# Two-layer graph attention with sparse neighbour lists and a dense fallback

A Trainium2 kernel in raw Bass, and a series of changes to it. Each change is traced through the code, then its result is given.

The kernel handles N = 6144 nodes with D = 128 features as T = 48 tiles of 128 rows, worked in NB = 12 groups of four. The sync engine streams each adjacency tile in three thirds of 2048 columns (144 loads) through `ring`, the scalar engine turns each into `sign`, and the tensor engine folds it in PSUM so that the vector engine can extract up to 16 neighbours per row. GpSimd gathers neighbour features into `X` (for the last group into `X_late`) and, for the second layer, 131-word records from the DRAM `tables` into the three `E` buffers; `E0` first holds the input as `inp_sb`, and `arena` first holds `ring` and `sign`. Counting semaphores order the engines, and `Chain` makes an engine wait for its own previous instruction. If a capacity count exceeds `LIMIT`, `dense_path` recomputes everything.

## The inputs

The reference program's inputs, by name, type and shape:

~~~text
x: float32 [6144, 128]
adj: int32 [6144, 6144]
L0_gnn_input: float32 [6144, 128]
L0_gnn_weight: float32 [128, 128]
L1_gnn_W: float32 [128, 128]
L1_gnn_a: float32 [256, 1]
~~~

## The kernel

This version passes the check below. Parts that the changes do not touch are left out, as marked.

~~~python
import concourse.bass as bass
from concourse import mybir
import itertools
from contextlib import ExitStack
F32 = mybir.dt.float32
BF16 = mybir.dt.bfloat16
I32 = mybir.dt.int32
U32 = mybir.dt.uint32
U8 = mybir.dt.uint8
F8 = mybir.dt.float8e4
ALU = mybir.AluOpType
ACT = mybir.ActivationFunctionType
AX = mybir.AxisListType.X
P = 128
EPS = 1e-5
TEMPERATURE = 0.07
NEG_PAD = float(-2 ** 32 + 1)
NEG = -1000000000.0
THR = 0.0001
ALPHA = 0.2
RSQRT_SEED = float(0x5F3759DF)
LIMIT = 0
class Chain:
    def __init__(self, eng, sem):
        self.eng, self.sem, self.n = eng, sem, 0
    def __call__(self, ins):
        self.n += 1
        ins.then_inc(self.sem, 1)
        self.eng.wait_ge(self.sem, self.n)
    def step(self):
        self.n += 1
        self.eng.sem_inc(self.sem, 1)
        self.eng.wait_ge(self.sem, self.n)
    def reset(self):
        self.eng.sem_clear(self.sem)
        self.n = 0
# ... lines 37 to 44 left out
def dense_path(nc, x, adj, inp, w0, w1, a, out):
    N, D = x.shape
    T = N // P
    C = 512
    NC = N // C
    Q = C // P
# ... lines 51 to 54 left out
    with ExitStack() as ctx:
        def sb(name, shape, dt=F32):
            return ctx.enter_context(nc.sbuf_tensor("d_" + name, shape, dt))
        def sem(name):
            return ctx.enter_context(nc.semaphore("d_" + name))
# ... lines 60 to 94 left out
        def pb(name):
            return ctx.enter_context(nc.psum_tensor("d_" + name, [P, C], F32))
# ... lines 97 to 105 left out
            def _(sp):
                sp.dma_start(x_all[:], x_v).then_inc(loaded, 16)
                sp.dma_start(values[:], inp_v).then_inc(loaded, 16)
                sp.dma_start(w_sb[:, 0, :], w0).then_inc(loaded, 16)
                sp.dma_start(w_sb[:, 1, :], w1).then_inc(loaded, 16)
                sp.dma_start(a_sb[:], a_v, allow_slow_non_contiguous=True).then_inc(loaded, 16)
                sp.wait_ge(loaded, 80)
            @block.gpsimd
            def _(pool):
                pool.memset(ident[:], 0.0).then_inc(ident_z, 1)
                pool.memset(ones[:], 1.0).then_inc(ones_r, 1)
                pool.memset(zero_c[:], 0.0)
                pool.wait_ge(ident_z, 1)
                pool.affine_select(out=ident[:], in_=ident[:], compare_op=ALU.not_equal, fill=1.0, base=0,
                                   pattern=[[-1, P]], channel_multiplier=1).then_inc(ident_r, 1)
            @block.vector
            def _(dve):
                dve.wait_ge(loaded, 80)
                dve.wait_ge(ones_r, 1)
                nc.vector.tensor_scalar(a_dst_b[:], ones[:], a_sb[:, 1:2], None, ALU.mult).then_inc(bcast_r, 1)
            @block.scalar
            def _(act):
                act.wait_ge(ident_r, 1)
            @block.tensor
            def _(pe):
                pe.wait_ge(ident_r, 1)
        def layer_norm_relu(link, xt):
            link(nc.vector.bn_stats(stats[:], xt))
            link(nc.vector.bn_aggr(mv[:], stats[:]))
            link(nc.vector.tensor_scalar(mv[:, 1:2], mv[:, 1:2], EPS, None, ALU.add))
            rsqrt(nc, link, rstd[:], mv[:, 1:2], nt1[:], nt2[:])
            link(nc.vector.tensor_scalar(hid[:], xt, mv[:, 0:1], rstd[:], ALU.subtract, ALU.mult))
            return nc.vector.tensor_scalar(hid[:], hid[:], 0.0, None, ALU.max)
        with nc.Block() as block:
            key_loaded, key_turned, key_kept = sem("key_loaded"), sem("key_turned"), sem("key_kept")
            @block.sync
            def _(sp):
                sp.sem_inc(key_turned, 1)
                with sp.Fori(0, T) as t:
                    sp.wait_ge(key_turned, t + 1)
                    sp.dma_start(key_in[:], inp_v[:, t, :]).then_inc(key_loaded, 16)
            @block.tensor
            def _(pe):
                pe.wait_ge(ident_r, 1)
                pe.sem_inc(key_kept, 1)
                with pe.Fori(0, T) as t:
                    pe.wait_ge(key_loaded, t * 16 + 16)
                    pe.wait_ge(key_kept, t + 1)
                    nc.tensor.transpose(tp_ps[0][:, 0:P], key_in[:], ident[:]).then_inc(key_turned, 1)
            @block.scalar
            def _(act):
                with act.Fori(0, T) as t:
                    act.wait_ge(key_turned, t + 2)
                    nc.scalar.copy(keys_t[:, bass.ds(t * P, P)], tp_ps[0][:, 0:P]).then_inc(key_kept, 1)
        def attention(layer):
            def lsem(name):
                return sem(f"{name}{layer}")
# ... lines 163 to 170 left out
            with nc.Block() as block:
                @block.sync
                def _(sp):
                    sp.sem_inc(adj_used, 1)
                    with sp.Fori(0, T) as t:
                        sp.wait_ge(adj_used, t + 1)
                        sp.dma_start(adj_sb[:], adj[bass.ds(t * P, P), :]).then_inc(adj_loaded, 16)
                @block.gpsimd
                def _(pool):
# ... lines 180 to 249 left out
                def _(act):
                    with act.Fori(0, T) as t:
# ... lines 252 to 257 left out
                        nc.scalar.activation(scores[:], scores[:], ACT.Exp, bias=zero_c[:],
                                             scale=1.0 if layer else 1.0 / TEMPERATURE,
                                             accum_out=row_sum[:]).then_inc(exp_r, 1)
                        for c in range(NC):
                            act.wait_ge(turned, t * NC + (c + 1))
                            nc.scalar.copy(p_t[:, c % 2, :], tp_ps[c % 2][:]).then_inc(turned_kept, 1)
                        if layer:
                            act.wait_ge(z_r, t + 1)
                            nc.scalar.activation(zneg[:], zneg[:], ACT.Exp, bias=zero_c[:], scale=1.0).then_inc(e_r, 1)
                @block.tensor
                def _(pe):
                    def mix(c):
                        for q in range(Q):
                            k = c * Q + q
                            last = nc.tensor.matmul(out_ps[:, 0:D], p_t[:, c % 2, q * P:(q + 1) * P], values[:, k, :],
                                                    start=(k == 0), stop=(k == T - 1))
                        return last
                    pe.sem_inc(row_done, 1)
                    with pe.Fori(0, T) as t:
                        if layer == 0:
# ... lines 278 to 280 left out
                            nc.tensor.matmul(sm_ps[:, P:2 * P], w_sb[:, 0, :], hid_t[:],
                                             start=True, stop=True).then_inc(proj_r, 1)
                            pe.wait_ge(proj_kept, t + 1)
                            for c in range(NC):
                                if c >= 2:
                                    pe.wait_ge(score_used, t * NC + (c - 1))
                                nc.tensor.matmul(sc_ps[c % 2][:], proj_t[:], keys_t[:, c * C:(c + 1) * C],
                                                 start=True, stop=True).then_inc(score_r, 1)
                            pe.wait_ge(exp_r, t + 1)
                        else:
# ... lines 291 to 311 left out
        with nc.Block() as block:
# ... lines 313 to 323 left out
            def _(pe):
                pe.wait_ge(bcast_r, 1)
                pe.sem_inc(valid_kept, 1)
                with pe.Fori(0, T) as t:
# ... lines 328 to 331 left out
                    nc.tensor.matmul(tp_ps[1][:, P:2 * P], w_sb[:, 1, :], hid_t[:], start=True,
                                     stop=True).then_inc(both_r, 1)
                    pe.wait_ge(both_kept, 2 * t + 2)
                    pe.wait_ge(valid_kept, t + 1)
                    nc.tensor.matmul(sm_ps[:, 0:P], a_dst_b[:], proj_t[:], start=True, stop=True)
                    nc.tensor.matmul(out_ps[:, 0:P], ones[:], proj_t[:], start=True, stop=True)
                    nc.tensor.matmul(sm_ps[:, 2 * P:2 * P + 1], proj_t[:], a_sb[:, 0:1], start=True,
                                     stop=True).then_inc(parts_r, 1)
            @block.scalar
            def _(act):
                with act.Fori(0, T) as t:
# ... lines 343 to 347 left out
                    act.wait_ge(parts_r, t + 1)
                    nc.scalar.copy(keys_t[:, bass.ds(t * P, P)], sm_ps[:, 0:P]).then_inc(parts_kept, 1)
                    nc.scalar.copy(src_all[:, bass.ds(t, 1)], sm_ps[:, 2 * P:2 * P + 1]).then_inc(parts_kept, 1)
                    act.wait_ge(parts_kept, 2 * t + 2)
        attention(1)
# ... lines 353 to 355 left out
            def _(sp):
                sp.dma_start(out_v, x_all[:]).then_inc(stored, 16)
                sp.wait_ge(stored, 16)
def fast_path(nc, x, adj, inp, w0, w1, a, out, overflow):
    N, D = x.shape
    T = N // P
    B = 4
    SIZES = [B] * (T // B)
    PART = 16
    NB = len(SIZES)
    FROM = [sum(SIZES[:b]) for b in range(NB)]
    FOLD = 512
    BLOCKS = N // FOLD
    G = 3
    THIRD = N // G
    TB = THIRD // FOLD
    RING = 4
    QUARTERS = 4
    NKEY = QUARTERS * 8
    LEVELS = 3
    SLOTS = 16
    BG = B * G
    LW = 2 * SLOTS + 1
    LP = LW + 1
    FEW = 4
    REC = D + 3
    BIAS_E = 127
    FAR = 1e30
    KEY_BITS = 9
    SMALL = 448
    PIECES = 3
    RW = PIECES * SLOTS
    GAP = 512.0
    Q = 8
    NQ = T // Q
    QG = Q * G
    PK = 3 * PIECES + 1
    inp_v = inp.rearrange("(p t) d -> p t d", p=P)
    a_v = a.rearrange("(k d) o -> d (k o)", k=2)
    tables = [nc.dram_tensor(f"table{g}", [THIRD, REC], F32, kind="Internal").ap() for g in range(G)]
    def rows_of(tensor, b, start=0):
        t0, size = FROM[b] - start, SIZES[b]
        return tensor[t0 * P:(t0 + size) * P, :].rearrange("(p j) d -> p j d", j=size)
    def table_of(b):
        g = FROM[b] * P // THIRD
        return rows_of(tables[g], b, g * THIRD // P)
    def last_of(g):
        return max(b for b in range(NB) if FROM[b] * P < (g + 1) * THIRD)
    ctx = ExitStack()
    with ctx:
        def sb(name, shape, dt=F32):
            return ctx.enter_context(nc.sbuf_tensor(name, shape, dt))
        def sem(name):
            return ctx.enter_context(nc.semaphore(name))
        def bank(name):
            return ctx.enter_context(nc.psum_tensor(name, [P, 512], F32))
        x_all = sb("x_all", [P, T, D])
        E0 = sb("E0", [P, T, REC])
        arena = sb("arena", [P, 2 * T * REC])
        inp_sb = E0[:].rearrange("p t c -> p (t c)")[:, 0:T * D].rearrange("p (t d) -> p t d", d=D)
        ring = arena[:, 0:RING * THIRD].bitcast(I32).rearrange("p (r c) -> p r c", r=RING)
        sign = arena[:, RING * THIRD:RING * THIRD * 3 // 2].bitcast(BF16).rearrange("p (r c) -> p r c", r=RING)
        E = [E0[:]] + [arena[:, i * T * REC:(i + 1) * T * REC].rearrange("p (t c) -> p t c", c=REC) for i in range(2)]
        X_late = arena[:, T * REC:T * REC + BG * D].rearrange("p (e d) -> p e d", d=D)
        R_all = sb("R_all", [P, T * G, P], F8)
        RT_all = sb("RT_all", [P, T * G, P], F8)
        ohs_all = sb("ohs_all", [P, T * G, SLOTS], BF16)
        idx_all = sb("idx_all", [P, T * G], U32)
        idx_near = sb("idx_near", [P, T, G], U32)
        src_all = sb("src_all", [P, T])
        pen_all = sb("pen_all", [P, T, SLOTS], BF16)
        empty_all = sb("empty_all", [P, T])
        keys = sb("keys", [P, 2, B, QUARTERS, 8], I32)
        cand = sb("cand", [P, B, LEVELS, NKEY])
# ... lines 430 to 434 left out
        exp_i = sb("exp_i", [P, B * NKEY], I32)
        top_i = sb("top_i", [P, B * NKEY], I32)
        above = sb("above", [P, G, B, SLOTS])
        cum = sb("cum", [P, G + 1, B])
        deg = sb("deg", [P, B, G], BF16)
        over_rest = sb("over_rest", [P, B * NKEY])
        over_key = sb("over_key", [P, B * QUARTERS])
        over_list = sb("over_list", [P, B])
        over_end = sb("over_end", [P, BG])
        over = sb("over", [P, 4])
        over1 = sb("over1", [P, 1])
        below = sb("below", [P, BG, P], BF16)
        pick = sb("pick", [P, BG, 2, SLOTS])
        idx_f = sb("idx_f", [P, BG])
        spare_row = sb("spare_row", [P, B, G])
        no_edge = sb("no_edge", [P, BG])
        X = sb("X", [P, 2, BG, D])
        mean_w = sb("mean_w", [P, B, D])
        g_r = sb("g_r", [P, B, D])
        g3 = sb("g3", [P, PIECES, B, D], BF16)
        hx = sb("hx", [P, B, D])
        hx_t = sb("hx_t", [P, B, P])
        hid = sb("hid", [P, B, D])
        hid_t = sb("hid_t", [P, B, P])
        RTp = sb("RTp", [P, BG, P])
        s_e = sb("s_e", [P, 2, BG])
        s_w = sb("s_w", [P, BG])
# ... lines 462 to 507 left out
        K = [bank("K0"), bank("K1")]
        SA, SB = bank("SA"), bank("SB")
        G0, G1 = bank("G0"), bank("G1")
        W0, W1 = bank("W0"), bank("W1")
        def spread_bank(t):
            return [G0, G1, W0, G0][t]
        def one_hot_bank(k):
            return [G1, G0][k % 2]
# ... lines 516 to 542 left out
        def tiles(b):
            return bass.ds(FROM[b], SIZES[b])
        def edges(b):
            return bass.ds(FROM[b] * G, SIZES[b] * G)
        def wait(eng, s, value):
            if value > 0:
                eng.wait_ge(s, value)
        def x_of(b):
            return X_late if b == NB - 1 else X[:, b % 2]
        def att_of(b):
            return {NB - 2: K[1], NB - 1: K[0]}.get(b, W1)
        def small_of(b):
            return SA[:, SMALL:SMALL + 3 * SIZES[b]]
        def cols(bank_, b):
            return bank_[:, 0:SIZES[b] * D].rearrange("p (b m) -> p b m", m=D)
        def quads(bank_):
            return bank_[:].rearrange("p (b m) -> p b m", b=B)
        X_flat = X[:].rearrange("p q e d -> p (q e d)")
        def late(start):
            return X_flat[:, start:start + B * D].rearrange("p (b d) -> p b d", d=D)
# ... lines 563 to 579 left out
        RPARTS = [sum((SIZES[k] * G + 3) // 4 for k in range(b)) for b in range(NB + 1)]
        def parts_of(b):
            return RPARTS[b + 1] - RPARTS[b]
# ... lines 583 to 585 left out
        def halves(j):
            return [b for b in range(NB) if FROM[b] // B == j]
        def rows4(j):
            return bass.ds(j * B, B)
        def rows8(i):
            return bass.ds(i * Q, Q)
        def edges8(i):
            return bass.ds(i * QG, QG)
        with nc.Block() as block:
            @block.sync
            def _(sp):
                def store(b):
                    sp.wait_ge(rec_r, b + 1)
                    sp.dma_start(table_of(b), hs[:, b % 2, 0:SIZES[b], :]).then_inc(table_stored[b % 2], 16)
                for n in range(NB):
                    for u in range(SIZES[n]):
                        for third in range(G):
                            load = (FROM[n] + u) * G + third
                            wait(sp, signed, load - RING + 1)
                            sp.dma_start(ring[:, load % RING, :],
                                         rows_of(adj, n)[:, u, third * THIRD:(third + 1) * THIRD]
                                         ).then_inc(adj_loaded[load % RING], 16)
                            if load == RING - 1:
                                sp.dma_start(w_sb[:, 0, :], w0).then_inc(w_loaded, 16)
                                sp.dma_start(w_sb[:, 1, :], w1).then_inc(w_loaded, 16)
                                sp.dma_start(a_sb[:, 0:2], a_v, allow_slow_non_contiguous=True).then_inc(w_loaded, 16)
                                full = (NB - 2) * B
                                sp.dma_start(x_all[:, 0:full, :].rearrange("p (b j) d -> p b j d", j=B),
# ... lines 614 to 625 left out
                def own(j):
                    for b in halves(j):
                        at = FROM[b] - j * B
                        sp.dma_start(hs[:, j % 2, at:at + SIZES[b], :], table_of(b)).then_inc(h2_r[j % 2], 16)
                own(0)
                own(1)
# ... lines 632 to 640 left out
            def _(pool):
# ... lines 642 to 650 left out
                link(pool.memset(key_one[0:1, :], 1.0))
                link(pool.memset(key_one[32:33, :], 1.0))
                link(pool.memset(key_add[0:1, :], float(FOLD // 2 << BLOCKS)))
                pool.iota(key_add[32:33, :], pattern=[[1, FOLD]], base=-(FOLD // 2), channel_multiplier=0,
                          allow_small_or_imprecise_dtypes=True).then_inc(key_const, 1)
                pool.wait_ge(key_const, 1)
                pool.memset(ident[:], 0.0)
                pool.memset(tri_lt[:], 1.0)
                pool.memset(tri_le[:], 1.0)
                pool.memset(ones[:], 1.0)
                pool.memset(a_sb[:, 2:3], 1.0)
                pool.memset(cum[:, G, :], 0.0)
                pool.memset(hs[:], 0.0)
                pool.memset(step_of[:], 0.0)
                link(pool.memset(zero_c[:], 0.0))
                pool.affine_select(out=ident[:], in_=ident[:], compare_op=ALU.not_equal, fill=1.0, base=0,
                                   pattern=[[-1, P]], channel_multiplier=1)
                link(pool.affine_select(out=step_of[:], in_=step_of[:], compare_op=ALU.not_equal, fill=1.0, base=0,
                                        pattern=[[-1, P]], channel_multiplier=1))
                pool.affine_select(out=step_of[:], in_=step_of[:], compare_op=ALU.not_equal, fill=-1.0, base=1,
                                   pattern=[[-1, P]], channel_multiplier=1)
                pool.affine_select(out=tri_lt[:], in_=tri_lt[:], compare_op=ALU.is_gt, fill=0.0, base=0,
                                   pattern=[[1, P]], channel_multiplier=-1)
                pool.affine_select(out=tri_le[:], in_=tri_le[:], compare_op=ALU.is_ge, fill=0.0, base=0,
                                   pattern=[[1, P]], channel_multiplier=-1)
                pool.iota(iota_b[:], pattern=[[1, P]], base=0, channel_multiplier=0,
                          allow_small_or_imprecise_dtypes=True)
                pool.iota(spare_row[:], pattern=[[1, B], [THIRD, G]], base=1, channel_multiplier=15,
                          allow_small_or_imprecise_dtypes=True)
                pool.iota(slot_of[:], pattern=[[0, BG], [-1, SLOTS]], base=0, channel_multiplier=1,
                          allow_small_or_imprecise_dtypes=True).then_inc(pool_const, 1)
                pool.wait_ge(pool_const, 1)
                link.reset()
                def neighbours(b, first, last):
                    pool.wait_ge(idx_r, b + 1)
                    if b < NB - 1:
                        wait(pool, att_r, b - 1)
                    for e in range(first, last):
                        at = FROM[b] * G + e
                        pool.indirect_dma_start(
                            out=x_of(b)[:, e, :], out_offset=None, in_=inp,
                            in_offset=bass.IndirectOffsetOnAxis(ap=idx_all[:, at:at + 1], axis=0)
                        ).then_inc(X_r[b], 16)
                def scale_mean(b):
                    if b == 0:
                        pool.wait_ge(mean_kept, 1)
                    pool.wait_ge(empty_r, b + 1)
                    size = SIZES[b]
                    link(pool.tensor_tensor(mean_w[:, 0:size], mean_b[:].unsqueeze(1).broadcast_to([P, size, D]),
                                            empty_all[:, tiles(b)].unsqueeze(2).broadcast_to([P, size, D]), ALU.mult))
                def add_mean(b):
                    pool.wait_ge(hx_r, b + 1)
                    pool.tensor_tensor(x_all[:, tiles(b), :], x_all[:, tiles(b), :], mean_w[:, 0:SIZES[b]], ALU.add
                                       ).then_inc(mean_added, 1)
                    pool.wait_ge(mean_added, b + 1)
                def pause():
                    for _ in range(2):
                        link(pool.memset(mean_w[:], 0.0))
                def records(g, first, last):
                    for t in range(first, last):
                        pool.indirect_dma_start(
                            out=E[g][:, t, :], out_offset=None, in_=tables[g],
                            in_offset=bass.IndirectOffsetOnAxis(ap=idx_near[:, t, g:g + 1], axis=0)
                        ).then_inc(E_r[g][t // Q], 16)
                        if t % FEW == FEW - 1:
                            pause()
                def third_stored(g):
                    for q in range(2):
                        pool.wait_ge(table_stored[q], 16 * len(range(q, last_of(g) + 1, 2)))
                EARLY = 8
                for n in range(1, NB):
                    neighbours(n - 1, 0, BG // 2)
                    if n >= 2:
                        scale_mean(n - 2)
                        add_mean(n - 2)
                    neighbours(n - 1, BG // 2, BG)
                    if n == EARLY:
                        pool.wait_ge(inp_summed, 1)
                        third_stored(0)
                    if n >= EARLY:
                        for k in range(3):
                            first = 12 * (n - EARLY) + 4 * k
                            if first + 4 <= FROM[n]:
                                pool.wait_ge(folded, min((FROM[n] + SIZES[n]) * G + 2 * k + 2, T * G))
                                records(0, first, first + 4)
                pool.wait_ge(folded, T * G)
                scale_mean(NB - 2)
                add_mean(NB - 2)
                third_stored(1)
                records(1, 0, 2 * Q)
                neighbours(NB - 1, 0, BG // 2)
                scale_mean(NB - 1)
                add_mean(NB - 1)
                neighbours(NB - 1, BG // 2, BG)
                records(1, 2 * Q, 5 * Q)
                records(0, FROM[NB - 1], T)
                third_stored(2)
                records(2, 0, 2 * Q)
                records(1, 5 * Q, T)
                records(2, 2 * Q, T)
            @block.scalar
            def _(act):
                link = Chain(act, act_chain)
                act.wait_ge(key_const, 1)
                def convert(n, c):
                    load = FROM[n] * G + c
                    act.wait_ge(adj_loaded[load % RING], (load // RING + 1) * 16)
                    wait(act, folded, load - RING + 1)
                    nc.scalar.activation(sign[:, load % RING, :], ring[:, load % RING, :], ACT.Sign, bias=half_c[:],
                                         scale=1.0).then_inc(signed, 1)
                def hidden_x(b):
                    act.wait_ge(ln_x_r, (FROM[b] + SIZES[b] - 1) // PART + 1)
                    wait(act, hx_turned, b)
                    for t in range(SIZES[b]):
                        tile = FROM[b] + t
                        last = nc.scalar.activation(hx[:, t, :], x_all[:, tile, :], ACT.Relu,
                                                    bias=shift_x[:, tile:tile + 1], scale=rstd_x[:, tile:tile + 1])
                    last.then_inc(hx_r, 1)
                def keep_turned_x(b):
                    act.wait_ge(hx_turned, b + 1)
                    wait(act, g_made, b)
                    nc.scalar.copy(hx_t[:, 0:SIZES[b]], cols(W0, b)).then_inc(hx_kept, 1)
                def keep_high(b):
                    act.wait_ge(g_made, b + 1)
                    wait(act, spread_r, FROM[b])
                    nc.scalar.copy(g3[:, 0, 0:SIZES[b]], cols(W0, b)).then_inc(g_high, 1)
                def keep_R(b):
                    for i in range(0, SIZES[b] * G, 4):
                        width = min(4, SIZES[b] * G - i)
                        act.wait_ge(R_made, RPARTS[b] + i // 4 + 1)
                        nc.scalar.copy(R_all[:, bass.ds(FROM[b] * G + i, width), :],
                                       one_hot_bank(i // 4)[:, 0:width * P].rearrange("p (e r) -> p e r", r=P),
                                       saturate=False).then_inc(R_r, 1)
                def keep_RT(b):
                    for i in range(0, SIZES[b] * G, 4):
                        width = min(4, SIZES[b] * G - i)
                        act.wait_ge(RT_made, RPARTS[b] + i // 4 + 1)
                        nc.scalar.copy(RT_all[:, bass.ds(FROM[b] * G + i, width), :],
                                       one_hot_bank(parts_of(b) + i // 4)[:, 0:width * P].rearrange("p (e r) -> p e r", r=P),
                                       saturate=False).then_inc(RT_r, 1)
                def keep_h(b):
                    act.wait_ge(h_r, b + 1)
                    wait(act, table_stored[b % 2], 16 * (b // 2))
                    nc.scalar.copy(hs[:, b % 2, 0:SIZES[b], 0:D], cols(W1, b)).then_inc(h_kept, 1)
                def exponent(b):
                    act.wait_ge(centred, b + 1)
                    nc.scalar.activation(ex[:, 0:SIZES[b]], sc[:, 0:SIZES[b]], ACT.Exp, bias=zero_c[:],
                                         scale=1.0 / TEMPERATURE).then_inc(ex_r, 1)
                def exponent_of_edges(b):
                    act.wait_ge(d_r, b + 1)
                    nc.scalar.activation(x_e[:, 0:SIZES[b] * G], d_e[:, 0:SIZES[b] * G], ACT.Exp, bias=zero_c[:],
                                         scale=1.0 / TEMPERATURE).then_inc(exp_e_r, 1)
                def hidden(b):
                    act.wait_ge(ln_r, b + 1)
                    wait(act, hid_turned, b)
                    for t in range(SIZES[b]):
                        last = nc.scalar.activation(hid[:, t, :], x_all[:, FROM[b] + t, :], ACT.Relu,
                                                    bias=shift[:, t:t + 1], scale=rstd[:, t:t + 1])
                    last.then_inc(hid_r, 1)
                def keep_turned(b):
                    act.wait_ge(hid_turned, b + 1)
                    wait(act, h_r, b)
                    nc.scalar.copy(hid_t[:, 0:SIZES[b]], cols(W1, b)).then_inc(hid_kept, 1)
# ... lines 814 to 816 left out
                    def more(count):
                        for c in itertools.islice(loads, count):
                            convert(n, c)
# ... lines 820 to 852 left out
                def elu_parts(j):
                    act.wait_ge(z_r, j + 1)
                    link(nc.scalar.activation(zr[j % 2], z[j % 2], ACT.Relu, bias=zero_c[:], scale=-1.0))
                    nc.scalar.activation(zr[j % 2], zr[j % 2], ACT.Exp, bias=zero_c[:], scale=-1.0).then_inc(e_r, 1)
                def exponent2(i):
                    act.wait_ge(cen2, i + 1)
                    nc.scalar.activation(ex2, sc2, ACT.Exp, bias=zero_c[:], scale=1.0).then_inc(ex2_r, 1)
                def exponent2_of_edges(i):
                    act.wait_ge(d2_r, i + 1)
                    nc.scalar.activation(x2_e, u_e.rearrange("p t g -> p (t g)"), ACT.Exp, bias=zero_c[:],
                                         scale=1.0).then_inc(exp2_e_r, 1)
                for i in range(NQ + 2):
                    if 0 <= i - 1 < NQ:
# ... lines 866 to 873 left out
            def _(dve):
# ... lines 875 to 925 left out
                def spread_lists(b):
                    q, size = b % 2, SIZES[b]
                    ts(pen_all[:, tiles(b), :], above[:, 0, 0:size], -1.0, FAR, ALU.add, ALU.mult)
                    tt(over_list[:, 0:size], over_list[:, 0:size], lists[:, 0:size, SLOTS - 1], ALU.max)
                    ts(empty_all[:, tiles(b)], cum[:, 0, 0:size], 0.0, None, ALU.is_equal).then_inc(empty_r, 1)
                    per_third = lists[:, 0:size].unsqueeze(2).broadcast_to([P, size, G, SLOTS])
                    link(copy(lists3[:, q, 0:size, :, 0:SLOTS], per_third))
                    link(tt(lists3[:, q, 0:size, :, SLOTS:2 * SLOTS], per_third, lists3[:, q, 0:size, :, 0:SLOTS],
                            ALU.subtract))
                def ends_of_rows(b):
                    q, size = b % 2, SIZES[b]
                    n_e = size * G
                    dve.wait_ge(pref_r, b + 1)
                    tt(below[:, 0:n_e], iota_b[:].unsqueeze(1).broadcast_to([P, n_e, P]),
                       SA[:, BG:BG + n_e].unsqueeze(2).broadcast_to([P, n_e, P]), ALU.is_lt).then_inc(below_r, 1)
                    tt(lists3[:, q, 0:size, :, 2 * SLOTS].rearrange("p b g -> p g b"),
                       SA[:, 0:n_e].rearrange("p (b g) -> p g b", g=G), cum[:, 1:G + 1, 0:size], ALU.subtract)
                    tt(over_end[:, 0:n_e], over_end[:, 0:n_e], SA[:, BG:BG + n_e], ALU.max).then_inc(lists3_r, 1)
                def columns_of_edges(b):
                    size = SIZES[b]
                    n_e = size * G
                    dve.wait_ge(lists_r, b + 1)
                    led = SA[:, 0:n_e * LW].rearrange("p (e c) -> p e c", c=LW)
                    link(tt(ohs_all[:, edges(b), :], slot_of[:, 0:n_e],
                            led[:, :, 2 * SLOTS:2 * SLOTS + 1].broadcast_to([P, n_e, SLOTS]), ALU.is_equal))
                    tt(pick[:, 0:n_e], ohs_all[:, edges(b), :].unsqueeze(2).broadcast_to([P, n_e, 2, SLOTS]),
                       led[:, :, 0:2 * SLOTS].rearrange("p e (c s) -> p e c s", c=2), ALU.mult).then_inc(lists_kept, 1)
                    dve.wait_ge(lists_kept, b + 1)
                    link(nc.vector.reduce_sum(idx_f[:, 0:n_e], pick[:, 0:n_e].rearrange("p e c s -> p e (c s)"), AX))
                    link(stt(no_edge[:, 0:n_e], idx_f[:, 0:n_e], 0.0,
                             spare_row[:, 0:size].rearrange("p b g -> p (b g)"), ALU.is_equal, ALU.mult))
                    link(tt(idx_f[:, 0:n_e], idx_f[:, 0:n_e], no_edge[:, 0:n_e], ALU.add))
                    ts(idx_all[:, edges(b)], idx_f[:, 0:n_e], -1.0, None, ALU.add)
                    for g in range(G):
                        last = ts(idx_near[:, tiles(b), g], idx_f[:, 0:n_e].rearrange("p (b g) -> p b g", g=G)[:, :, g],
                                  float(g * THIRD + 1), float(-g * THIRD - 1), ALU.max, ALU.add)
                    last.then_inc(idx_r, 1)
                def record(b):
                    q, size = b % 2, SIZES[b]
                    dve.wait_ge(h_r, b + 1)
                    part = small_of(b).rearrange("p (b c) -> p b c", c=3)
                    copy(src_all[:, tiles(b)], part[:, :, 0])
                    link(ts(cap[:, 0:size], part[:, :, 2], 0.0, 2 * FAR, ALU.not_equal, ALU.mult))
                    dve.wait_ge(h_kept, b + 1)
                    dst = hs[:, q, 0:size, D + 2]
                    pieces = hs_b[:, q, 0:size]
                    link(stt(dst, cap[:, 0:size], -FAR, part[:, :, 1], ALU.add, ALU.min))
                    link(copy(pieces[:, :, 2 * D], dst))
                    link(tt(dst_w[:, 0:size], dst, pieces[:, :, 2 * D], ALU.subtract))
                    link(copy(pieces[:, :, 2 * D + 1], dst_w[:, 0:size]))
                    tt(pieces[:, :, 2 * D + 2], dst_w[:, 0:size], pieces[:, :, 2 * D + 1], ALU.subtract).then_inc(rec_r, 1)
                def score(b):
                    n_e = SIZES[b] * G
                    dve.wait_ge(X_r[b], n_e * 16)
                    for t in range(SIZES[b]):
                        dve.wait_ge(spread_r, FROM[b] + t + 1)
                        for e in range(t * G, (t + 1) * G):
                            g = e - t * G
                            prod = spread_bank(t)[:, g * P:(g + 1) * P]
                            last = stt(prod, prod, 1.0, x_of(b)[:, e, :], ALU.mult, ALU.mult,
                                       accum_out=s_e[:, b % 2, e:e + 1])
                        last.then_inc(spread_used, 1)
                def pieces_of_scores(b):
                    n_e = SIZES[b] * G
                    s, parts = s_e[:, b % 2, 0:n_e], s3[:, 0:n_e]
                    dve.wait_ge(spread_used, FROM[b] + SIZES[b])
                    link(copy(parts[:, :, 0], s))
                    link(tt(s_w[:, 0:n_e], s, parts[:, :, 0], ALU.subtract))
                    link(copy(parts[:, :, 1], s_w[:, 0:n_e]))
                    link(tt(parts[:, :, 2], s_w[:, 0:n_e], parts[:, :, 1], ALU.subtract))
                    tt(pick3[:, 0:n_e], ohs_all[:, edges(b), :].unsqueeze(2).broadcast_to([P, n_e, PIECES, SLOTS]),
                       parts.unsqueeze(3).broadcast_to([P, n_e, PIECES, SLOTS]), ALU.mult).then_inc(so_r, 1)
                def split_g(b):
                    size = SIZES[b]
                    dve.wait_ge(g_high, b + 1)
                    link(tt(g_r[:, 0:size], cols(W0, b), g3[:, 0, 0:size], ALU.subtract))
                    link(copy(g3[:, 1, 0:size], g_r[:, 0:size]))
                    tt(g3[:, 2, 0:size], g_r[:, 0:size], g3[:, 1, 0:size], ALU.subtract).then_inc(g3_r, 1)
                def centre(b):
# ... lines 1005 to 1009 left out
                    link(nc.vector.reduce_max(top, score_, AX))
                    tt(score_, score_, mi[:, 0:size, 0:1].broadcast_to([P, size, SLOTS]), ALU.subtract).then_inc(centred, 1)
                def normalise(b):
                    size = SIZES[b]
# ... lines 1014 to 1021 left out
                def differences(b):
                    n_e = SIZES[b] * G
                    dve.wait_ge(pe_r, b + 1)
                    link(nc.vector.reduce_sum(
                        mie[:, 0:n_e], SB[:, B * RW:B * RW + n_e * 2 * PIECES].rearrange("p (e c k) -> p e k c", c=PIECES, k=2),
                        AX))
                    tt(d_e[:, 0:n_e], s_e[:, b % 2, 0:n_e], mie[:, 0:n_e, 0], ALU.subtract).then_inc(d_r, 1)
                def shares(b):
                    n_e = SIZES[b] * G
# ... lines 1031 to 1035 left out
                def rsqrt_of(rstd_, var_, half_, newton_):
                    link(ts(rstd_.bitcast(I32), var_.bitcast(I32), -0.5, RSQRT_SEED, ALU.mult, ALU.add))
                    for _ in range(3):
                        link(tt(newton_, rstd_, rstd_, ALU.mult))
                        link(tt(newton_, newton_, half_, ALU.mult))
                        link(stt(rstd_, newton_, 1.5, rstd_, ALU.add, ALU.mult))
                def norms_of_x(k):
# ... lines 1043 to 1051 left out
                    rsqrt_of(rstd_x[:, part], var_x[:], half_x[:], newton_x[:])
                    stt(shift_x[:, part], mv_x[:, :, 0], -1.0, rstd_x[:, part], ALU.mult, ALU.mult).then_inc(ln_x_r, 1)
                def add_attention(b):
                    dve.wait_ge(mean_added, b + 1)
# ... lines 1056 to 1063 left out
                def norms(b):
                    ts(var[:], mv[:, :, 1], EPS, None, ALU.add)
                    link(ts(half_var[:], mv[:, :, 1], EPS, -0.5, ALU.add, ALU.mult))
                    wait(dve, hid_r, b)
                    rsqrt_of(rstd[:], var[:], half_var[:], newton[:])
                    stt(shift[:], mv[:, :, 0], -1.0, rstd[:], ALU.mult, ALU.mult).then_inc(ln_r, 1)
                for n in range(NB + 5):
                    b1, b2, b3, b4 = n - 1, n - 2, n - 3, n - 4
# ... lines 1072 to 1113 left out
                    if n == 0:
                        dve.wait_ge(inp_loaded, 16)
                        nc.vector.reduce_sum(inp_sum[:], inp_sb.rearrange("p t d -> p d t"), AX).then_inc(inp_summed, 1)
                    if 0 <= b2 < NB:
                        differences(b2)
# ... lines 1119 to 1127 left out
                link(ts(over[:, 3:4], over[:, 3:4], float(P), None, ALU.is_gt))
                nc.vector.reduce_sum(over1[:], over[:], AX).then_inc(over_r, 1)
                dve.wait_ge(over_sum, 1)
                copy(overflow[0:1, 0:1], SB[0:1, 511:512])
# ... lines 1132 to 1140 left out
                def centre2(i):
# ... lines 1142 to 1148 left out
                    link(nc.vector.reduce_max(pk[:, :, 1], sc2, AX))
                    tt(sc2, sc2, pk[:, :, 1:2].broadcast_to([P, Q, SLOTS]), ALU.subtract).then_inc(cen2, 1)
                    nc.vector.reduce_sum(nval, vm2, AX)
                def norm2(i):
# ... lines 1153 to 1161 left out
                def spread_shares(i):
                    return S3[i % 2][:, 0:QG * PK].rearrange("p (e k) -> p e k", k=PK)
                def differences2(i):
# ... lines 1165 to 1172 left out
                    link(tt(u_e, u_e, m[:, :, :, 1], ALU.subtract))
                    ts(u_e, u_e, 0.0, None, ALU.min).then_inc(d2_r, 1)
                def weights2(i):
                    dve.wait_ge(exp2_e_r, i + 1)
                    link(tt(w_e, x2_e, m3[:, :, 2], ALU.mult))
                    link(stt(w_e, w_e, THR, w_e, ALU.is_ge, ALU.mult))
                    link(tt(w_e, w_e, spread_shares(i)[:, :, PK - 1], ALU.mult))
                def shares2(j):
                    wait(dve, att2_r, j - 1)
                    e = bass.ds(j * BG, BG)
                    w = w_e[:, (j % 2) * BG:(j % 2 + 1) * BG]
                    tt(RTp2[j % 2], RT_all[:, e, :], w.unsqueeze(2).broadcast_to([P, BG, P]), ALU.mult).then_inc(RTp2_r, 1)
                def add_own(j):
                    dve.wait_ge(att2_r, j + 1)
                    dve.wait_ge(h2_r[j % 2], 16 * sum(len(halves(k)) for k in range(j % 2, j + 1, 2)))
                    tt(z[j % 2], quads(att2[j % 4]), h2[j % 2], ALU.add).then_inc(z_r, 1)
                def result(j):
                    dve.wait_ge(z_r, j + 1)
                    link(stt(x_all[:, rows4(j), :], z[j % 2], 0.0, x_all[:, rows4(j), :], ALU.max, ALU.add))
                    dve.wait_ge(e_r, j + 1)
                    stt(x_all[:, rows4(j), :], zr[j % 2], -1.0, x_all[:, rows4(j), :], ALU.add, ALU.add).then_inc(out_r, 1)
                for i in range(NQ + 2):
                    e1, e2 = 0 <= i - 1 < NQ, 0 <= i - 2
# ... lines 1196 to 1317 left out
                def project_hx(b):
                    pe.wait_ge(hx_kept, b + 1)
                    for t in range(SIZES[b]):
                        last = mm(W0[:, t * D:(t + 1) * D], hx_t[:, t, :], w_sb[:, 0, :], start=True, stop=True)
                    last.then_inc(g_made, 1)
                def turn_hid(b):
                    pe.wait_ge(hid_r, b + 1)
                    wait(pe, h_kept, b)
                    for t in range(SIZES[b]):
                        last = tr(W1[:, t * P:(t + 1) * P], hid[:, t, :], ident[:])
                    last.then_inc(hid_turned, 1)
# ... lines 1329 to 1339 left out
                    def more(count):
                        for c in itertools.islice(loads, count):
                            fold(n, c)
# ... lines 1343 to 1422 left out
def build(nc, *args):
    with nc.sbuf_tensor("overflow", [P, 1], I32) as overflow:
        fast_path(nc, *args, overflow)
        overflowed = nc.values_load(overflow[0:1, 0:1], min_val=0, max_val=4 * P)
        with nc.If(overflowed > LIMIT):
            dense_path(nc, *args)
        nc.end_ifs()
INPUTS = ["x", "adj", "L0_gnn_input", "L0_gnn_weight", "L1_gnn_W", "L1_gnn_a"]
def kernel(**inputs):
# ... lines 1432 to 1436 left out
    for name in INPUTS:
        array = np.ascontiguousarray(inputs[name])
        arrays["in_" + name] = array
        args.append(nc.dram_tensor("in_" + name, array.shape, mybir.dt.from_np(array.dtype), kind="ExternalInput").ap())
    out = nc.dram_tensor("out_x", arrays["in_x"].shape, F32, kind="ExternalOutput").ap()
# ... lines 1442 to 1445 left out
~~~

## The check

Each version is built for the chip and then run in the instruction-level simulator with its race detector on. The run must end, and the outputs must be finite and agree with the reference within bounds. A version can fail by a data race (a PSUM bank conflict among them), a semaphore race, a deadlock, NaN or inf, wrong values, a read of memory that it has not written, or a refusal by the build. The simulator fills memory that was never written with NaN and refuses most reads of bytes that still belong to an earlier tile.

## Change 1, to the kernel above

~~~diff
--- before.py
+++ after.py
@@ -369,7 +369,7 @@
     G = 3
     THIRD = N // G
     TB = THIRD // FOLD
-    RING = 4
+    RING = 5
     QUARTERS = 4
     NKEY = QUARTERS * 8
     LEVELS = 3
@@ -411,10 +411,11 @@
             return ctx.enter_context(nc.psum_tensor(name, [P, 512], F32))
         x_all = sb("x_all", [P, T, D])
         E0 = sb("E0", [P, T, REC])
-        arena = sb("arena", [P, 2 * T * REC])
+        arena = sb("arena", [P, max(2 * T * REC, RING * THIRD * 5 // 4)])
         inp_sb = E0[:].rearrange("p t c -> p (t c)")[:, 0:T * D].rearrange("p (t d) -> p t d", d=D)
-        ring = arena[:, 0:RING * THIRD].bitcast(I32).rearrange("p (r c) -> p r c", r=RING)
-        sign = arena[:, RING * THIRD:RING * THIRD * 3 // 2].bitcast(BF16).rearrange("p (r c) -> p r c", r=RING)
+        at_sign = RING * THIRD
+        ring = arena[:, 0:at_sign].bitcast(I32).rearrange("p (r c) -> p r c", r=RING)
+        sign = arena[:, at_sign:RING * THIRD * 5 // 4].bitcast(F8).rearrange("p (r c) -> p r c", r=RING)
         E = [E0[:]] + [arena[:, i * T * REC:(i + 1) * T * REC].rearrange("p (t c) -> p t c", c=REC) for i in range(2)]
         X_late = arena[:, T * REC:T * REC + BG * D].rearrange("p (e d) -> p e d", d=D)
         R_all = sb("R_all", [P, T * G, P], F8)
@@ -757,7 +758,7 @@
                     act.wait_ge(adj_loaded[load % RING], (load // RING + 1) * 16)
                     wait(act, folded, load - RING + 1)
                     nc.scalar.activation(sign[:, load % RING, :], ring[:, load % RING, :], ACT.Sign, bias=half_c[:],
-                                         scale=1.0).then_inc(signed, 1)
+                                         scale=1.0, saturate=False).then_inc(signed, 1)
                 def hidden_x(b):
                     act.wait_ge(ln_x_r, (FROM[b] + SIZES[b] - 1) // PART + 1)
                     wait(act, hx_turned, b)
~~~

The change deepens the adjacency ring from four slots to five, stores the `sign` tiles as `F8` instead of `BF16`, and sizes `arena` to the larger of its two uses. Two things are to be checked: whether the `F8` `sign` tiles carry exact values that the matmuls in `fold` accept, and whether `signed`, `folded` and `adj_loaded` keep every reuse of a five-slot `ring` ordered.

`convert` writes `sign` with `ACT.Sign`, which yields only -1, 0 and 1. `F8` holds all three exactly, and `saturate=False` has nothing to clip. The view spans 5 * 2048 / 4 = 2560 words, which `bitcast` turns into 10240 one-byte elements, five slots of 2048, so the indexing is unchanged. The Trainium skill, "TensorE: Matmul & The Clock Gate", says that fp8 without DoubleRow passes one element per cell per cycle, like bf16, with FP32 accumulation. The folded sums stay the same.

Load L uses slot L % 5. SP waits for `signed` at L - 4, so load L - 5 has been read out of `ring`. ACT waits for `adj_loaded[load % RING]` at (L // 5 + 1) * 16, the slot's full count, and for `folded` at L - 4, so the old `sign` slot is consumed. Both thresholds are one lower than with four slots, so no wait is harder to meet.

`arena` becomes max(12576, 12800) words, and `sign` ends exactly there. `E[1]`, `E[2]` and `X_late` are filled only after `pool.wait_ge(folded, T * G)`, all 144 folds.

Verdict: it passes the check.

Result: the version passed the check.

## Change 2, on top of change 1

~~~diff
--- before.py
+++ after.py
@@ -369,7 +369,7 @@
     G = 3
     THIRD = N // G
     TB = THIRD // FOLD
-    RING = 5
+    RING = 4
     QUARTERS = 4
     NKEY = QUARTERS * 8
     LEVELS = 3
~~~

The change sets `RING` back to four and keeps the `F8` form of `sign` and the computed size of `arena`. Two things are to be checked: whether the waits on `signed`, `folded` and `adj_loaded` protect each slot of `ring` and `sign` at the new depth, and whether the views `ring`, `sign`, `E` and `X_late` stay inside `arena` and share its bytes only in safe order.

Load L now uses slot L % 4. `wait(sp, signed, load - RING + 1)` asks for L - 3 conversions, so load L - 4 has left `ring` before SP refills the slot. ACT waits for `adj_loaded[load % RING]` at (L // 4 + 1) * 16; only one load per slot is in flight, so that count means all its bytes landed. ACT also waits for `folded` at L - 3, so the fold of load L - 4 has read the `sign` slot. Each reuse wait points at an older load, and loads 0 to 3 need none of the reuse waits, so no circle forms.

`ring` takes words 0 to 8191 and `sign` 8192 to 10239. `arena` has max(12576, 10240) = 12576 words, and `E[2]` ends at 2 * 48 * 131 = 12576. `X_late` spans 6288 to 7823. Every gather into these views follows `pool.wait_ge(folded, T * G)`, when all 144 loads are folded. `E[2]` overlays `X_late`, but `records(2, 0, 2 * Q)` follows `third_stored(2)`, which waits for the stored record of group 11, computed from the rows in `X_late`.

Verdict: it passes the check.

Result: the version passed the check.

## Change 3, to the kernel above

~~~diff
--- before.py
+++ after.py
@@ -979,11 +979,9 @@
                     dve.wait_ge(X_r[b], n_e * 16)
                     for t in range(SIZES[b]):
                         dve.wait_ge(spread_r, FROM[b] + t + 1)
-                        for e in range(t * G, (t + 1) * G):
-                            g = e - t * G
-                            prod = spread_bank(t)[:, g * P:(g + 1) * P]
-                            last = stt(prod, prod, 1.0, x_of(b)[:, e, :], ALU.mult, ALU.mult,
-                                       accum_out=s_e[:, b % 2, e:e + 1])
+                        prod = spread_bank(t)[:, 0:G * P].rearrange("p (g d) -> p g d", g=G)
+                        link(tt(prod, prod, x_of(b)[:, t * G:(t + 1) * G, :], ALU.mult))
+                        last = nc.vector.reduce_sum(s_e[:, b % 2, t * G:(t + 1) * G], prod, AX)
                         last.then_inc(spread_used, 1)
                 def pieces_of_scores(b):
                     n_e = SIZES[b] * G
~~~

The change replaces three fused multiply-and-accumulate instructions per tile in `score` with one product over all three edges, written in place in PSUM, and one `reduce_sum` into `s_e`. Two things are to be checked: whether the `link` between product and sum orders the read of `prod` after its write, and whether `spread_used` is raised only once the bank from `spread_bank` is free for reuse.

The product stands inside `link(...)`. `Chain.__call__` attaches `then_inc` to it and makes DVE wait for the new count, so `reduce_sum` starts only after all 384 products have been written. Product and sum use one view `prod` of shape [128, 3, 128], 384 of the bank's 512 fp32 columns. The product takes `prod` from PSUM and `x_of(b)` from SBUF, which meets the limit of one PSUM tensor input stated in the Trainium skill, "PSUM — Partial Sum Buffer". The sum over the last axis fills columns `t * G:(t + 1) * G` of `s_e`, the three columns that the `accum_out` operands filled.

`last` is now the `reduce_sum`, the final instruction of tile t in `score` to touch its bank. Its `then_inc(spread_used, 1)` fires on its completion, and the linked product has completed earlier, so the bank is free at that count. There is still one increment per tile, four per group and 48 in all. `pieces_of_scores` waits for `spread_used` at `FROM[b] + SIZES[b]`, so all twelve score columns are finished when it reads them. The earlier wait on `spread_r` is unchanged.

Verdict: it passes the check.

Result: the version passed the check.

## Change 4, on top of change 3

~~~diff
--- before.py
+++ after.py
@@ -444,9 +444,9 @@
         over = sb("over", [P, 4])
         over1 = sb("over1", [P, 1])
         below = sb("below", [P, BG, P], BF16)
+        led = sb("led", [P, BG, LW])
         pick = sb("pick", [P, BG, 2, SLOTS])
         idx_f = sb("idx_f", [P, BG])
-        spare_row = sb("spare_row", [P, B, G])
         no_edge = sb("no_edge", [P, BG])
         X = sb("X", [P, 2, BG, D])
         mean_w = sb("mean_w", [P, B, D])
@@ -660,6 +660,9 @@
                 pool.memset(ones[:], 1.0)
                 pool.memset(a_sb[:, 2:3], 1.0)
                 pool.memset(cum[:, G, :], 0.0)
+                pool.memset(X[:], 0.0)
+                pool.memset(E0[:].rearrange("p t c -> p (t c)")[:, T * D:T * REC], 0.0)
+                pool.memset(arena[:, RING * THIRD * 3 // 2:2 * T * REC], 0.0)
                 pool.memset(hs[:], 0.0)
                 pool.memset(step_of[:], 0.0)
                 link(pool.memset(zero_c[:], 0.0))
@@ -675,8 +678,6 @@
                                    pattern=[[1, P]], channel_multiplier=-1)
                 pool.iota(iota_b[:], pattern=[[1, P]], base=0, channel_multiplier=0,
                           allow_small_or_imprecise_dtypes=True)
-                pool.iota(spare_row[:], pattern=[[1, B], [THIRD, G]], base=1, channel_multiplier=15,
-                          allow_small_or_imprecise_dtypes=True)
                 pool.iota(slot_of[:], pattern=[[0, BG], [-1, SLOTS]], base=0, channel_multiplier=1,
                           allow_small_or_imprecise_dtypes=True).then_inc(pool_const, 1)
                 pool.wait_ge(pool_const, 1)
@@ -689,7 +690,8 @@
                         at = FROM[b] * G + e
                         pool.indirect_dma_start(
                             out=x_of(b)[:, e, :], out_offset=None, in_=inp,
-                            in_offset=bass.IndirectOffsetOnAxis(ap=idx_all[:, at:at + 1], axis=0)
+                            in_offset=bass.IndirectOffsetOnAxis(ap=idx_all[:, at:at + 1], axis=0),
+                            bounds_check=N - 1, oob_is_err=False
                         ).then_inc(X_r[b], 16)
                 def scale_mean(b):
                     if b == 0:
@@ -710,7 +712,8 @@
                     for t in range(first, last):
                         pool.indirect_dma_start(
                             out=E[g][:, t, :], out_offset=None, in_=tables[g],
-                            in_offset=bass.IndirectOffsetOnAxis(ap=idx_near[:, t, g:g + 1], axis=0)
+                            in_offset=bass.IndirectOffsetOnAxis(ap=idx_near[:, t, g:g + 1], axis=0),
+                            bounds_check=THIRD - 1, oob_is_err=False
                         ).then_inc(E_r[g][t // Q], 16)
                         if t % FEW == FEW - 1:
                             pause()
@@ -945,15 +948,14 @@
                     size = SIZES[b]
                     n_e = size * G
                     dve.wait_ge(lists_r, b + 1)
-                    led = SA[:, 0:n_e * LW].rearrange("p (e c) -> p e c", c=LW)
+                    copy(led[:, 0:n_e], SA[:, 0:n_e * LW].rearrange("p (e c) -> p e c", c=LW)).then_inc(lists_kept, 1)
+                    dve.wait_ge(lists_kept, b + 1)
                     link(tt(ohs_all[:, edges(b), :], slot_of[:, 0:n_e],
-                            led[:, :, 2 * SLOTS:2 * SLOTS + 1].broadcast_to([P, n_e, SLOTS]), ALU.is_equal))
-                    tt(pick[:, 0:n_e], ohs_all[:, edges(b), :].unsqueeze(2).broadcast_to([P, n_e, 2, SLOTS]),
-                       led[:, :, 0:2 * SLOTS].rearrange("p e (c s) -> p e c s", c=2), ALU.mult).then_inc(lists_kept, 1)
-                    dve.wait_ge(lists_kept, b + 1)
+                            led[:, 0:n_e, 2 * SLOTS:2 * SLOTS + 1].broadcast_to([P, n_e, SLOTS]), ALU.is_equal))
+                    link(tt(pick[:, 0:n_e], ohs_all[:, edges(b), :].unsqueeze(2).broadcast_to([P, n_e, 2, SLOTS]),
+                            led[:, 0:n_e, 0:2 * SLOTS].rearrange("p e (c s) -> p e c s", c=2), ALU.mult))
                     link(nc.vector.reduce_sum(idx_f[:, 0:n_e], pick[:, 0:n_e].rearrange("p e c s -> p e (c s)"), AX))
-                    link(stt(no_edge[:, 0:n_e], idx_f[:, 0:n_e], 0.0,
-                             spare_row[:, 0:size].rearrange("p b g -> p (b g)"), ALU.is_equal, ALU.mult))
+                    link(ts(no_edge[:, 0:n_e], idx_f[:, 0:n_e], 0.0, 2.0 * N, ALU.is_equal, ALU.mult))
                     link(tt(idx_f[:, 0:n_e], idx_f[:, 0:n_e], no_edge[:, 0:n_e], ALU.add))
                     ts(idx_all[:, edges(b)], idx_f[:, 0:n_e], -1.0, None, ALU.add)
                     for g in range(G):
~~~

The change copies `SA` into `led` before use, and replaces spare rows by out-of-range indices that the gathers skip, with memsets of `X` and parts of `E0` and `arena`. Two things are to be checked: whether `lists_kept` frees `SA` only after its last read, and whether every row a skipped gather leaves in `X`, `X_late` or `E` holds finite values under each dtype that reads it.

`copy(led[:, 0:n_e], SA[...])` is now the only read of `SA` in `columns_of_edges`, and it carries `then_inc(lists_kept, 1)`. The instructions after `dve.wait_ge(lists_kept, b + 1)` read `led`, so `SA` is released once per group, after its last read there.

A missing edge has `idx_f` 0 and gains 2.0 * N = 12288. For third 0, `idx_near` becomes 12287, above `THIRD - 1` = 2047, so the gather skips that row of `E0` and old bytes remain. `inp_sb` filled words 0 to 6143 of `E0`, and the memset clears only words from 6144 on. Columns D to D + 2 of record t lie at t * 131 + 128 onward, inside `inp_sb` for every t up to 45.

`record(b)` lays out these bytes as bf16 `pieces` at 2 * D to 2 * D + 2. In a skipped row they include low halves of fp32 inputs, plain mantissa bits. About one in 256 has an all-ones exponent field, so across the skipped rows some pieces read as NaN, and multiplying by a one-hot zero keeps NaN. `E[2]` shares the fault over `X_late`'s rows, but its gathers start after all those of `E0`.

Verdict: it produces NaN or inf.

Result: the version produced NaN or inf.

~~~text
NonfiniteError: E0 has 80 nan elements, 0.16276041666666669%
~~~

## Change 5, on top of change 3

~~~diff
--- before.py
+++ after.py
@@ -444,9 +444,9 @@
         over = sb("over", [P, 4])
         over1 = sb("over1", [P, 1])
         below = sb("below", [P, BG, P], BF16)
+        led = sb("led", [P, BG, LW])
         pick = sb("pick", [P, BG, 2, SLOTS])
         idx_f = sb("idx_f", [P, BG])
-        spare_row = sb("spare_row", [P, B, G])
         no_edge = sb("no_edge", [P, BG])
         X = sb("X", [P, 2, BG, D])
         mean_w = sb("mean_w", [P, B, D])
@@ -660,6 +660,9 @@
                 pool.memset(ones[:], 1.0)
                 pool.memset(a_sb[:, 2:3], 1.0)
                 pool.memset(cum[:, G, :], 0.0)
+                pool.memset(X[:], 0.0)
+                pool.memset(E0[:, (T * D) // REC:T, :], 0.0)
+                pool.memset(arena[:, RING * THIRD * 3 // 2:2 * T * REC], 0.0)
                 pool.memset(hs[:], 0.0)
                 pool.memset(step_of[:], 0.0)
                 link(pool.memset(zero_c[:], 0.0))
@@ -675,8 +678,6 @@
                                    pattern=[[1, P]], channel_multiplier=-1)
                 pool.iota(iota_b[:], pattern=[[1, P]], base=0, channel_multiplier=0,
                           allow_small_or_imprecise_dtypes=True)
-                pool.iota(spare_row[:], pattern=[[1, B], [THIRD, G]], base=1, channel_multiplier=15,
-                          allow_small_or_imprecise_dtypes=True)
                 pool.iota(slot_of[:], pattern=[[0, BG], [-1, SLOTS]], base=0, channel_multiplier=1,
                           allow_small_or_imprecise_dtypes=True).then_inc(pool_const, 1)
                 pool.wait_ge(pool_const, 1)
@@ -689,7 +690,8 @@
                         at = FROM[b] * G + e
                         pool.indirect_dma_start(
                             out=x_of(b)[:, e, :], out_offset=None, in_=inp,
-                            in_offset=bass.IndirectOffsetOnAxis(ap=idx_all[:, at:at + 1], axis=0)
+                            in_offset=bass.IndirectOffsetOnAxis(ap=idx_all[:, at:at + 1], axis=0),
+                            bounds_check=N - 1, oob_is_err=False
                         ).then_inc(X_r[b], 16)
                 def scale_mean(b):
                     if b == 0:
@@ -710,10 +712,13 @@
                     for t in range(first, last):
                         pool.indirect_dma_start(
                             out=E[g][:, t, :], out_offset=None, in_=tables[g],
-                            in_offset=bass.IndirectOffsetOnAxis(ap=idx_near[:, t, g:g + 1], axis=0)
+                            in_offset=bass.IndirectOffsetOnAxis(ap=idx_near[:, t, g:g + 1], axis=0),
+                            bounds_check=THIRD - 1, oob_is_err=False
                         ).then_inc(E_r[g][t // Q], 16)
                         if t % FEW == FEW - 1:
                             pause()
+                def no_record(g):
+                    link(pool.memset(E[g][:, :, D:REC], 0.0))
                 def third_stored(g):
                     for q in range(2):
                         pool.wait_ge(table_stored[q], 16 * len(range(q, last_of(g) + 1, 2)))
@@ -945,15 +950,14 @@
                     size = SIZES[b]
                     n_e = size * G
                     dve.wait_ge(lists_r, b + 1)
-                    led = SA[:, 0:n_e * LW].rearrange("p (e c) -> p e c", c=LW)
+                    copy(led[:, 0:n_e], SA[:, 0:n_e * LW].rearrange("p (e c) -> p e c", c=LW)).then_inc(lists_kept, 1)
+                    dve.wait_ge(lists_kept, b + 1)
                     link(tt(ohs_all[:, edges(b), :], slot_of[:, 0:n_e],
-                            led[:, :, 2 * SLOTS:2 * SLOTS + 1].broadcast_to([P, n_e, SLOTS]), ALU.is_equal))
-                    tt(pick[:, 0:n_e], ohs_all[:, edges(b), :].unsqueeze(2).broadcast_to([P, n_e, 2, SLOTS]),
-                       led[:, :, 0:2 * SLOTS].rearrange("p e (c s) -> p e c s", c=2), ALU.mult).then_inc(lists_kept, 1)
-                    dve.wait_ge(lists_kept, b + 1)
+                            led[:, 0:n_e, 2 * SLOTS:2 * SLOTS + 1].broadcast_to([P, n_e, SLOTS]), ALU.is_equal))
+                    link(tt(pick[:, 0:n_e], ohs_all[:, edges(b), :].unsqueeze(2).broadcast_to([P, n_e, 2, SLOTS]),
+                            led[:, 0:n_e, 0:2 * SLOTS].rearrange("p e (c s) -> p e c s", c=2), ALU.mult))
                     link(nc.vector.reduce_sum(idx_f[:, 0:n_e], pick[:, 0:n_e].rearrange("p e c s -> p e (c s)"), AX))
-                    link(stt(no_edge[:, 0:n_e], idx_f[:, 0:n_e], 0.0,
-                             spare_row[:, 0:size].rearrange("p b g -> p (b g)"), ALU.is_equal, ALU.mult))
+                    link(ts(no_edge[:, 0:n_e], idx_f[:, 0:n_e], 0.0, 2.0 * N, ALU.is_equal, ALU.mult))
                     link(tt(idx_f[:, 0:n_e], idx_f[:, 0:n_e], no_edge[:, 0:n_e], ALU.add))
                     ts(idx_all[:, edges(b)], idx_f[:, 0:n_e], -1.0, None, ALU.add)
                     for g in range(G):
~~~

The change copies `SA` into `led`, gives missing edges indices that the gathers skip, clears `X` and parts of `E0` and `arena`, and defines `no_record`. Two things are to be checked: whether the memset of `E0` is disjoint from, or ordered against, the load and reading of `inp_sb`, and whether record columns of `E` that skipped gathers leave unwritten are harmless to their readers.

`inp_sb` is the first T * D = 6144 words of each `E0` partition. The memset `E0[:, (T * D) // REC:T, :]` starts at record 6144 // 131 = 46, and 46 records end 118 words short of 6144. It therefore covers the last 118 words of `inp_sb`, columns 10 to 127 of input tile 47.

The load of `inp_sb` raises `inp_loaded`. SP's streaming loop is gated by `signed`, which ACT raises after `act.wait_ge(key_const, 1)`. Pool raises `key_const` with an `iota` ahead of this memset, and the count that covers the memset is the later `pool_const`. So Pool's progress as seen through `signed` stops short of the memset, and the DMA and the memset write the same 118 words unordered. DVE's wait on `inp_loaded` before `reduce_sum` does not order the two writes, so a memset that lands between the load and the sum would put zeros into `inp_sum`, on a chip too.

A second fault follows: `no_record` is defined, but Pool's schedule does not call it, so skipped rows of `E0` keep fp32 input bits where bf16 `pieces` belong. `records(0, ...)` begins at `n == EARLY`, long after the input load, so the race on `E0` comes first.

Verdict: it fails with a data race.

Result: the version failed with a data race.

~~~text
RaceCondition: Single-core race (core 0)
WRITE(E0) without proper synchronization with prior op WRITE(E0) which is Pool instruction #33, but this WRITE is only synchronized with Pool instructions through #25. The current op is SDMA packets on HWDGE queue of SP (qSPDynamicHW) engines 0,1,2,3,4,5,6,7,8,9,10,11,12,13,14,15 (#14 on engine 0).
Prior Instruction I-475 :  PL Memset out=[dt.float32@E0_set+6026:[[6288, 128], [1, 262]]] mode=Const constant=0 
Current Instruction I-70 :  SP DMACopy out=[dt.float32@E0_set:[[6288, 128], [1, 6144]]] in=[dt.float32@in_L0_gnn_input_set:[[6144, 128], [1, 6144]]] queue=qSPDynamicHW mode=Copy oob_is_err=True cce_op=AluOpType.bypass single_packet=False ant_dge_precooked=True  update:S[inp_loaded]+=16
~~~

## Change 6, on top of change 3

~~~diff
--- before.py
+++ after.py
@@ -444,9 +444,9 @@
         over = sb("over", [P, 4])
         over1 = sb("over1", [P, 1])
         below = sb("below", [P, BG, P], BF16)
+        led = sb("led", [P, BG, LW])
         pick = sb("pick", [P, BG, 2, SLOTS])
         idx_f = sb("idx_f", [P, BG])
-        spare_row = sb("spare_row", [P, B, G])
         no_edge = sb("no_edge", [P, BG])
         X = sb("X", [P, 2, BG, D])
         mean_w = sb("mean_w", [P, B, D])
@@ -675,8 +675,6 @@
                                    pattern=[[1, P]], channel_multiplier=-1)
                 pool.iota(iota_b[:], pattern=[[1, P]], base=0, channel_multiplier=0,
                           allow_small_or_imprecise_dtypes=True)
-                pool.iota(spare_row[:], pattern=[[1, B], [THIRD, G]], base=1, channel_multiplier=15,
-                          allow_small_or_imprecise_dtypes=True)
                 pool.iota(slot_of[:], pattern=[[0, BG], [-1, SLOTS]], base=0, channel_multiplier=1,
                           allow_small_or_imprecise_dtypes=True).then_inc(pool_const, 1)
                 pool.wait_ge(pool_const, 1)
@@ -689,7 +687,8 @@
                         at = FROM[b] * G + e
                         pool.indirect_dma_start(
                             out=x_of(b)[:, e, :], out_offset=None, in_=inp,
-                            in_offset=bass.IndirectOffsetOnAxis(ap=idx_all[:, at:at + 1], axis=0)
+                            in_offset=bass.IndirectOffsetOnAxis(ap=idx_all[:, at:at + 1], axis=0),
+                            bounds_check=N - 1, oob_is_err=False
                         ).then_inc(X_r[b], 16)
                 def scale_mean(b):
                     if b == 0:
@@ -710,10 +709,13 @@
                     for t in range(first, last):
                         pool.indirect_dma_start(
                             out=E[g][:, t, :], out_offset=None, in_=tables[g],
-                            in_offset=bass.IndirectOffsetOnAxis(ap=idx_near[:, t, g:g + 1], axis=0)
+                            in_offset=bass.IndirectOffsetOnAxis(ap=idx_near[:, t, g:g + 1], axis=0),
+                            bounds_check=THIRD - 1, oob_is_err=False
                         ).then_inc(E_r[g][t // Q], 16)
                         if t % FEW == FEW - 1:
                             pause()
+                def no_record(g):
+                    link(pool.memset(E[g][:, :, D:REC], 0.0))
                 def third_stored(g):
                     for q in range(2):
                         pool.wait_ge(table_stored[q], 16 * len(range(q, last_of(g) + 1, 2)))
@@ -727,6 +729,7 @@
                     if n == EARLY:
                         pool.wait_ge(inp_summed, 1)
                         third_stored(0)
+                        no_record(0)
                     if n >= EARLY:
                         for k in range(3):
                             first = 12 * (n - EARLY) + 4 * k
@@ -737,6 +740,7 @@
                 scale_mean(NB - 2)
                 add_mean(NB - 2)
                 third_stored(1)
+                no_record(1)
                 records(1, 0, 2 * Q)
                 neighbours(NB - 1, 0, BG // 2)
                 scale_mean(NB - 1)
@@ -745,6 +749,7 @@
                 records(1, 2 * Q, 5 * Q)
                 records(0, FROM[NB - 1], T)
                 third_stored(2)
+                no_record(2)
                 records(2, 0, 2 * Q)
                 records(1, 5 * Q, T)
                 records(2, 2 * Q, T)
@@ -945,15 +950,14 @@
                     size = SIZES[b]
                     n_e = size * G
                     dve.wait_ge(lists_r, b + 1)
-                    led = SA[:, 0:n_e * LW].rearrange("p (e c) -> p e c", c=LW)
+                    copy(led[:, 0:n_e], SA[:, 0:n_e * LW].rearrange("p (e c) -> p e c", c=LW)).then_inc(lists_kept, 1)
+                    dve.wait_ge(lists_kept, b + 1)
                     link(tt(ohs_all[:, edges(b), :], slot_of[:, 0:n_e],
-                            led[:, :, 2 * SLOTS:2 * SLOTS + 1].broadcast_to([P, n_e, SLOTS]), ALU.is_equal))
-                    tt(pick[:, 0:n_e], ohs_all[:, edges(b), :].unsqueeze(2).broadcast_to([P, n_e, 2, SLOTS]),
-                       led[:, :, 0:2 * SLOTS].rearrange("p e (c s) -> p e c s", c=2), ALU.mult).then_inc(lists_kept, 1)
-                    dve.wait_ge(lists_kept, b + 1)
+                            led[:, 0:n_e, 2 * SLOTS:2 * SLOTS + 1].broadcast_to([P, n_e, SLOTS]), ALU.is_equal))
+                    link(tt(pick[:, 0:n_e], ohs_all[:, edges(b), :].unsqueeze(2).broadcast_to([P, n_e, 2, SLOTS]),
+                            led[:, 0:n_e, 0:2 * SLOTS].rearrange("p e (c s) -> p e c s", c=2), ALU.mult))
                     link(nc.vector.reduce_sum(idx_f[:, 0:n_e], pick[:, 0:n_e].rearrange("p e c s -> p e (c s)"), AX))
-                    link(stt(no_edge[:, 0:n_e], idx_f[:, 0:n_e], 0.0,
-                             spare_row[:, 0:size].rearrange("p b g -> p (b g)"), ALU.is_equal, ALU.mult))
+                    link(ts(no_edge[:, 0:n_e], idx_f[:, 0:n_e], 0.0, 2.0 * N, ALU.is_equal, ALU.mult))
                     link(tt(idx_f[:, 0:n_e], idx_f[:, 0:n_e], no_edge[:, 0:n_e], ALU.add))
                     ts(idx_all[:, edges(b)], idx_f[:, 0:n_e], -1.0, None, ALU.add)
                     for g in range(G):
~~~

The change copies `SA` into `led`, gives missing edges indices that the gathers skip, and has `no_record` clear the last three columns of each `E` before its gathers. Two things are to be checked: whether the memsets in `no_record` come after the last use of the bytes they overwrite, and whether every element of `X` and `E` read after a skipped gather has been written with a finite value.

`no_record(0)` follows `pool.wait_ge(inp_summed, 1)`, when `inp_sb` has been summed. `no_record(1)` follows `pool.wait_ge(folded, T * G)`, when all 144 loads have left `ring` and `sign`. `no_record(2)` follows `third_stored(2)`, six stores on each `table_stored`, and group 11's record is computed from the rows in `X_late`. Each memset is linked ahead of its gathers, so these writes are in order.

A missing edge has `idx_f` 0, gains 2.0 * N = 12288, and gives `idx_all` 12287, above N - 1 = 6143. The gather into `x_of(b)[:, e, :]` skips that partition. For group 0 the target is `X[:, 0]`, freshly allocated, with `neighbours(0, ...)` supplying its rows, so a skipped partition keeps the NaN fill in all 128 words. `X_r[0]` still reaches 12 * 16 = 192, and `score(0)` multiplies `prod` by those rows.

`E0` has a similar hole: outside columns D:REC, words from T * D = 6144 up stay unwritten in skipped rows. Its gathers begin only at `n == EARLY`, so `X` is read first.

Verdict: it produces NaN or inf.

Result: the version produced NaN or inf.

~~~text
NonfiniteError: X has 13824 nan elements, 28.125%
~~~
